# State recurrence moved from a step-by-step scan beside attention to chunk-parallel sweeps after it, with a convergence check and a runtime fallback

A Trainium2 kernel in Tile, reviewed for correctness before it was run.

## The reference

~~~python
import numpy as np
import jax
import jax.numpy as jnp
def _softmax(x, axis=-1):
    return jax.nn.softmax(x, axis=axis)
def _gelu(x):
    return jax.nn.gelu(x, approximate=True)
def _silu(x):
    return jax.nn.silu(x)
def _sigmoid(x):
    return jax.nn.sigmoid(x)
def _layernorm(x, axis=-1, eps=1e-05):
    m = jnp.mean(x, axis=axis, keepdims=True)
    v = jnp.var(x, axis=axis, keepdims=True)
    return (x - m) / jnp.sqrt(v + eps)
def _scatter_add(tgt, idx, src, axis=0):
    return tgt.at[idx].add(src)
def _segment_sum(src, seg, n):
    return jax.ops.segment_sum(src, seg, n)
kernel_name = 'mk_xattn_seq_d1_seqx_r2_996935'
def setup_inputs(seed: int=0):
    np.random.seed(seed)
    _w = jnp.asarray
    def _rec_inputs():
        import jax
        import jax.numpy as jnp
        _rk = jax.random.key(seed)
        x = 7.22e-05 + 1 * jax.random.normal(jax.random.fold_in(_rk, 1), (1, 4096, 512), jnp.float32)
        _lenS = 4096 - jax.random.randint(jax.random.fold_in(_rk, 7), (1,), 0, max(1, 4096 // 4) + 1, jnp.int32)
        _lenS2 = 3202 - jax.random.randint(jax.random.fold_in(_rk, 8), (1,), 0, max(1, 3202 // 4) + 1, jnp.int32)
        _ctx_1024P = jax.random.normal(jax.random.fold_in(_rk, 11), (1, 16, 512), jnp.float32)
        _ctx_1024c = jax.random.dirichlet(jax.random.fold_in(_rk, 511), 0.3 * jnp.ones((16,), jnp.float32), (1, 3202))
        _ctx_1024t = jnp.einsum('bsk,bkd->bsd', _ctx_1024c, _ctx_1024P)
        _ctx_1024t = _ctx_1024t * jax.lax.rsqrt(jnp.mean(jnp.square(_ctx_1024t)) + 1e-12) * 0.953939
        ctx_1024 = 4.13588e-05 + 0.999923 * (_ctx_1024t + 0.3 * jax.random.normal(jax.random.fold_in(_rk, 611), (1, 3202, 512), jnp.float32))
        itok_BxS2_4_31999 = jax.random.randint(jax.random.fold_in(_rk, 12), (1, 3202), 4, 16000, jnp.int32)
        _ctxb_2048x64P = jax.random.normal(jax.random.fold_in(_rk, 13), (1, 16, 64), jnp.float32)
        _ctxb_2048x64c = jax.random.dirichlet(jax.random.fold_in(_rk, 513), 0.3 * jnp.ones((16,), jnp.float32), (1, 3202))
        _ctxb_2048x64t = jnp.einsum('bsk,bkd->bsd', _ctxb_2048x64c, _ctxb_2048x64P)
        _ctxb_2048x64t = _ctxb_2048x64t * jax.lax.rsqrt(jnp.mean(jnp.square(_ctxb_2048x64t)) + 1e-12) * 0.953939
        ctxb_2048x64 = 0.50053 + 0.288505 * (_ctxb_2048x64t + 0.3 * jax.random.normal(jax.random.fold_in(_rk, 613), (1, 3202, 64), jnp.float32))
        return (x, ctx_1024, itok_BxS2_4_31999, ctxb_2048x64)
    x, ctx_1024, itok_BxS2_4_31999, ctxb_2048x64 = _rec_inputs()
    def _L0_xattn_setup():
        import jax, jax.numpy as jnp
        import numpy as np
        BATCH, T, H, S, P, NH = (4, 1024, 512, 64, 64, 8)
        HD = H // NH
        def _layernorm(x, g, b):
            mu = jnp.mean(x, axis=-1, keepdims=True)
            var = jnp.mean((x - mu) ** 2, axis=-1, keepdims=True)
            return (x - mu) * jax.lax.rsqrt(var + 1e-05) * g + b
        def _mha(q_in, kv_in, W_qkv, b_qkv, W_o, b_o):
            Wq, Wk, Wv = jnp.split(W_qkv, 3, axis=0)
            bq, bk, bv = jnp.split(b_qkv, 3, axis=0)
            def heads(x, W, b):
                y = x @ W.T + b
                return y.reshape(y.shape[0], y.shape[1], NH, HD).transpose(0, 2, 1, 3)
            q, k, v = (heads(q_in, Wq, bq), heads(kv_in, Wk, bk), heads(kv_in, Wv, bv))
            scores = jnp.einsum('bhqd,bhkd->bhqk', q, k) * (1.0 / np.sqrt(HD))
            attn = jax.nn.softmax(scores, axis=-1)
            out = jnp.einsum('bhqk,bhkd->bhqd', attn, v)
            out = out.transpose(0, 2, 1, 3).reshape(q_in.shape)
            return out @ W_o.T + b_o
        key = jax.random.key(seed)
        ks = jax.random.split(key, 16)
        sH = 1.0 / np.sqrt(H)
        d = {}
        d['builder_state'] = jax.random.normal(ks[0], (BATCH, T, H), jnp.float32)
        d['base_state'] = jax.random.normal(ks[1], (BATCH, T, H), jnp.float32)
        d['input_ids'] = jax.random.randint(ks[2], (BATCH, T), 0, 16000)
        d['program_probs'] = jax.random.uniform(ks[3], (BATCH, T, P), jnp.float32)
        d['A'] = jax.random.normal(ks[4], (S, S), jnp.float32) * (0.5 / np.sqrt(S))
        d['Bmat'] = jax.random.normal(ks[5], (H, S), jnp.float32) * sH
        d['Cmat'] = jax.random.normal(ks[6], (S, H), jnp.float32) * (1.0 / np.sqrt(S))
        d['W_in'] = jax.random.normal(ks[7], (H, H), jnp.float32) * sH
        d['b_in'] = jnp.zeros((H,), jnp.float32)
        d['W_qkv'] = jax.random.normal(ks[8], (3 * H, H), jnp.float32) * sH
        d['b_qkv'] = jnp.zeros((3 * H,), jnp.float32)
        d['W_o'] = jax.random.normal(ks[9], (H, H), jnp.float32) * sH
        d['b_o'] = jnp.zeros((H,), jnp.float32)
        d['W_prog'] = jax.random.normal(ks[10], (H, P), jnp.float32) * (1.0 / np.sqrt(P))
        d['b_prog'] = jnp.zeros((H,), jnp.float32)
        d['g1'] = jnp.ones((H,), jnp.float32)
        d['beta1'] = jnp.zeros((H,), jnp.float32)
        d['g2'] = jnp.ones((H,), jnp.float32)
        d['beta2'] = jnp.zeros((H,), jnp.float32)
        return d
    _L0_xattn_all = _L0_xattn_setup()
    _L0_xattn_in = {k: v for k, v in _L0_xattn_all.items() if k in ('A', 'Bmat', 'Cmat', 'W_in', 'b_in', 'W_qkv', 'b_qkv', 'W_o', 'b_o', 'W_prog', 'b_prog', 'g1', 'beta1', 'g2', 'beta2')}
    del _L0_xattn_all
    return {'x': x, 'ctx_1024': ctx_1024, 'itok_BxS2_4_31999': itok_BxS2_4_31999, 'ctxb_2048x64': ctxb_2048x64, 'L0_xattn_A': _L0_xattn_in['A'], 'L0_xattn_Bmat': _L0_xattn_in['Bmat'], 'L0_xattn_Cmat': _L0_xattn_in['Cmat'], 'L0_xattn_W_in': _L0_xattn_in['W_in'], 'L0_xattn_b_in': _L0_xattn_in['b_in'], 'L0_xattn_W_qkv': _L0_xattn_in['W_qkv'], 'L0_xattn_b_qkv': _L0_xattn_in['b_qkv'], 'L0_xattn_W_o': _L0_xattn_in['W_o'], 'L0_xattn_b_o': _L0_xattn_in['b_o'], 'L0_xattn_W_prog': _L0_xattn_in['W_prog'], 'L0_xattn_b_prog': _L0_xattn_in['b_prog'], 'L0_xattn_g1': _L0_xattn_in['g1'], 'L0_xattn_beta1': _L0_xattn_in['beta1'], 'L0_xattn_g2': _L0_xattn_in['g2'], 'L0_xattn_beta2': _L0_xattn_in['beta2']}
def reference(x, ctx_1024, itok_BxS2_4_31999, ctxb_2048x64, L0_xattn_A, L0_xattn_Bmat, L0_xattn_Cmat, L0_xattn_W_in, L0_xattn_b_in, L0_xattn_W_qkv, L0_xattn_b_qkv, L0_xattn_W_o, L0_xattn_b_o, L0_xattn_W_prog, L0_xattn_b_prog, L0_xattn_g1, L0_xattn_beta1, L0_xattn_g2, L0_xattn_beta2):
    import jax
    import jax.numpy as jnp
    def _L0_xattn_ref(builder_state, base_state, input_ids, program_probs, A, Bmat, Cmat, W_in, b_in, W_qkv, b_qkv, W_o, b_o, W_prog, b_prog, g1, beta1, g2, beta2):
        import jax, jax.numpy as jnp
        import numpy as np
        BATCH, T, H, S, P, NH = (4, 1024, 512, 64, 64, 8)
        HD = H // NH
        def _layernorm(x, g, b):
            mu = jnp.mean(x, axis=-1, keepdims=True)
            var = jnp.mean((x - mu) ** 2, axis=-1, keepdims=True)
            return (x - mu) * jax.lax.rsqrt(var + 1e-05) * g + b
        def _mha(q_in, kv_in, W_qkv, b_qkv, W_o, b_o):
            Wq, Wk, Wv = jnp.split(W_qkv, 3, axis=0)
            bq, bk, bv = jnp.split(b_qkv, 3, axis=0)
            def heads(x, W, b):
                y = x @ W.T + b
                return y.reshape(y.shape[0], y.shape[1], NH, HD).transpose(0, 2, 1, 3)
            q, k, v = (heads(q_in, Wq, bq), heads(kv_in, Wk, bk), heads(kv_in, Wv, bv))
            scores = jnp.einsum('bhqd,bhkd->bhqk', q, k) * (1.0 / np.sqrt(HD))
            attn = jax.nn.softmax(scores, axis=-1)
            out = jnp.einsum('bhqk,bhkd->bhqd', attn, v)
            out = out.transpose(0, 2, 1, 3).reshape(q_in.shape)
            return out @ W_o.T + b_o
        residual = builder_state
        x = _layernorm(builder_state, g1, beta1)
        base_n = _layernorm(base_state, g1, beta1)
        x = residual + _mha(x, base_n, W_qkv, b_qkv, W_o, b_o)
        residual = x
        xn = _layernorm(x, g2, beta2)
        U = (xn @ W_in.T + b_in) @ Bmat
        def step(s, u_t):
            s = jax.nn.silu(s @ A.T) + u_t
            return (s, s)
        _, states = jax.lax.scan(step, jnp.zeros((builder_state.shape[0], S), U.dtype), U.transpose(1, 0, 2))
        ssm_out = jnp.einsum('tbs,sh->bth', states, Cmat)
        x = residual + ssm_out
        mod = program_probs.mean(axis=1) @ W_prog.T + b_prog
        return x + mod[:, None, :]
    x = _L0_xattn_ref(x, ctx_1024, itok_BxS2_4_31999, ctxb_2048x64, L0_xattn_A, L0_xattn_Bmat, L0_xattn_Cmat, L0_xattn_W_in, L0_xattn_b_in, L0_xattn_W_qkv, L0_xattn_b_qkv, L0_xattn_W_o, L0_xattn_b_o, L0_xattn_W_prog, L0_xattn_b_prog, L0_xattn_g1, L0_xattn_beta1, L0_xattn_g2, L0_xattn_beta2)
    return x
_drawn_inputs = setup_inputs
def setup_inputs(seed=0):
    import zlib
    import numpy as np
    out = dict(_drawn_inputs(seed))
    spreads = {'L0_xattn_b_in': (0.0, 0.1),
     'L0_xattn_b_qkv': (0.0, 0.1),
     'L0_xattn_b_o': (0.0, 0.1),
     'L0_xattn_b_prog': (0.0, 0.1),
     'L0_xattn_g1': (1.0, 0.2),
     'L0_xattn_beta1': (0.0, 0.1),
     'L0_xattn_g2': (1.0, 0.2),
     'L0_xattn_beta2': (0.0, 0.1)}
    factors = {}
    for name, (base, spread) in spreads.items():
        noise = np.random.default_rng([zlib.crc32(name.encode()), seed]).standard_normal(out[name].shape)
        drawn = base * np.exp(spread * noise) if base else spread * noise
        out[name] = jnp.asarray(drawn.astype(out[name].dtype))
    for name, factor in factors.items():
        out[name] = (out[name] * factor).astype(out[name].dtype)
    return out
~~~

## The kernel before

This version passed the check below.

~~~python
from contextlib import ExitStack
import concourse.bass as bass
import concourse.tile as tile
from concourse import mybir
from concourse.masks import make_identity
from concourse._compat import with_exitstack
F32 = mybir.dt.float32
AF = mybir.ActivationFunctionType
ALU = mybir.AluOpType
AX = mybir.AxisListType
PSUM = bass.MemoryType.PSUM
T, S2, H, NH, HD, NS = 4096, 3202, 512, 8, 64, 64
P = 128
NC = H // P
CK = 124
NCH = -(-S2 // CK)
GC = 4
QK = 458
NQK = -(-S2 // QK)
EK = 2 * GC * CK
NE = -(-S2 // EK)
EPS = 1e-5
def keys(c):
    return min(CK, S2 - c * CK)
@with_exitstack
def xattn_ssm_kernel(
    ctx: ExitStack,
    tc: tile.TileContext,
    x: bass.AP,
    ctx_in: bass.AP,
    ctxb: bass.AP,
    at: bass.AP,
    bmat: bass.AP,
    cmat: bass.AP,
    w_in: bass.AP,
    b_in: bass.AP,
    wqkv_t: bass.AP,
    b_qkv: bass.AP,
    wo_t: bass.AP,
    b_o: bass.AP,
    wprog_t: bass.AP,
    b_prog: bass.AP,
    g1: bass.AP,
    beta1: bass.AP,
    g2: bass.AP,
    beta2: bass.AP,
    out: bass.AP,
):
    nc = tc.nc
    const = ctx.enter_context(tc.tile_pool(name="const", bufs=1))
    ln = ctx.enter_context(tc.tile_pool(name="ln", bufs=2))
    ps_s = ctx.enter_context(tc.tile_pool(name="ps_s", bufs=3, space=PSUM))
    ps_t = ctx.enter_context(tc.tile_pool(name="ps_t", bufs=2, space=PSUM))
    ps_o = ctx.enter_context(tc.tile_pool(name="ps_o", bufs=1, space=PSUM))
    ps_m = ctx.enter_context(tc.tile_pool(name="ps_m", bufs=1, space=PSUM))
    ps_z = ctx.enter_context(tc.tile_pool(name="ps_z", bufs=1, space=PSUM))
    ident = const.tile([P, P], F32, name="ident")
    make_identity(nc, ident)
    ones = const.tile([P, 1], F32, name="ones")
    nc.vector.memset(ones, 1.0)
    neg_half = const.tile([P, 1], F32, name="neg_half")
    nc.gpsimd.memset(neg_half, -0.5)
    g1s = const.tile([P, NC], F32, name="g1s")
    be1s = const.tile([P, NC], F32, name="be1s")
    g2s = const.tile([P, NC], F32, name="g2s")
    be2s = const.tile([P, NC], F32, name="be2s")
    bqkv = const.tile([P, 3 * NC], F32, name="bqkv")
    for t, src in ((g1s, g1), (be1s, beta1), (g2s, g2), (be2s, beta2), (bqkv, b_qkv)):
        nc.sync.dma_start(t, src)
    kt = const.tile([P, NC, S2], F32, name="kt")
    v = const.tile([CK, NCH, H], F32, name="v")
    def normalize(xt, n, name):
        st = ln.tile([P, nc.vector.BN_STATS_DIM], F32, tag="st", name=f"st_{name}")
        nc.vector.bn_stats(st[:n], xt[:n])
        mv = ln.tile([P, nc.vector.BN_AGGR_DIM], F32, tag="mv", name=f"mv_{name}")
        nc.vector.bn_aggr(mv[:n], st[:n])
        ve = ln.tile([P, 1], F32, tag="ve", name=f"ve_{name}")
        nc.gpsimd.tensor_scalar(ve[:n], mv[:n, 1:2], EPS, None, ALU.add)
        rstd = ln.tile([P, 1], F32, tag="rstd", name=f"rstd_{name}")
        nc.gpsimd.tensor_tensor(rstd[:n], ve[:n], neg_half[:n], ALU.pow)
        xh = ln.tile([P, H], F32, tag="xh", name=f"xh_{name}")
        nc.vector.tensor_scalar(
            xh[:n], xt[:n], mv[:n, 0:1], rstd[:n], ALU.subtract, ALU.mult
        )
        return xh
    def affine_t(dst, xh, n, g, be, name):
        tp = ps_t.tile([P, NC, P], F32, tag="pt", name=f"tp_{name}")
        for c in range(NC):
            nc.tensor.transpose(
                tp[:, c, :n], xh[:n, c * P : (c + 1) * P], ident[:n, :n]
            )
        for c in range(NC):
            nc.vector.tensor_scalar(
                dst[:, c, :n],
                tp[:, c, :n],
                g[:, c : c + 1],
                be[:, c : c + 1],
                ALU.mult,
                ALU.add,
            )
    with tc.tile_pool(name="wkv", bufs=1) as wp, tc.tile_pool(
        name="cin", bufs=3
    ) as cin, tc.tile_pool(name="cT", bufs=2) as ctp:
        wk = wp.tile([P, NC, H], F32, name="wk")
        wv = wp.tile([P, NC, H], F32, name="wv")
        wsrc = wqkv_t.rearrange("(c p) o -> p c o", p=P)
        nc.scalar.dma_start(wk, wsrc[:, :, H : 2 * H])
        nc.scalar.dma_start(wv, wsrc[:, :, 2 * H : 3 * H])
        for g in range(0, NCH, GC):
            chunks = range(g, min(g + GC, NCH))
            k0 = g * CK
            n_g = sum(keys(c) for c in chunks)
            ct = ctp.tile([P, NC, GC * CK], F32, tag="ct", name=f"ct_{g}")
            for c in chunks:
                n, o = keys(c), (c - g) * CK
                xt = cin.tile([CK, H], F32, tag="cx", name=f"cx_{c}")
                nc.sync.dma_start(xt[:n], ctx_in[c * CK : c * CK + n, :])
                xh = normalize(xt, n, f"c{c}")
                affine_t(ct[:, :, o : o + n], xh, n, g1s, be1s, f"c{c}")
                pv = ps_s.tile([P, 512], F32, tag="s", name=f"pv_{c}")
                for i in range(NC):
                    nc.tensor.matmul(
                        pv[:n, :H],
                        ct[:, i, o : o + n],
                        wv[:, i, :],
                        start=(i == 0),
                        stop=(i == NC - 1),
                    )
                nc.scalar.copy(v[:n, c, :], pv[:n, :H])
            for hp in range(NC):
                pk = ps_s.tile([P, 512], F32, tag="s", name=f"pk_{g}_{hp}")
                for i in range(NC):
                    nc.tensor.matmul(
                        pk[:, :n_g],
                        wk[:, i, hp * P : (hp + 1) * P],
                        ct[:, i, :n_g],
                        start=(i == 0),
                        stop=(i == NC - 1),
                    )
                nc.scalar.activation(
                    kt[:, hp, k0 : k0 + n_g],
                    pk[:, :n_g],
                    AF.Identity,
                    bias=bqkv[:, NC + hp : NC + hp + 1],
                )
    wq = const.tile([P, NC, H], F32, name="wq")
    wo = const.tile([P, NC, H], F32, name="wo")
    nc.scalar.dma_start(wq, wqkv_t[:, 0:H].rearrange("(c p) o -> p c o", p=P))
    nc.scalar.dma_start(wo, wo_t.rearrange("(c p) o -> p c o", p=P))
    bo = const.tile([P, H], F32, name="bo")
    nc.scalar.dma_start(bo, b_o.partition_broadcast(P))
    a_t = const.tile([NS, NS], F32, name="a_t")
    nc.scalar.dma_start(a_t, at)
    a_half = const.tile([NS, NS], F32, name="a_half")
    nc.vector.tensor_scalar(a_half, a_t, 0.5, None, ALU.mult)
    c_aug = const.tile([NS + 1, H], F32, name="c_aug")
    nc.scalar.dma_start(c_aug[:NS], cmat)
    wc = const.tile([P, NC, NS], F32, name="wc")
    bu = const.tile([NS, 1], F32, name="bu")
    with tc.tile_pool(name="prep", bufs=1) as pp:
        win = pp.tile([P, NC, H], F32, name="win")
        nc.scalar.dma_start(win, w_in.rearrange("(c p) i -> p c i", p=P))
        bm = pp.tile([P, NC, NS], F32, name="bm")
        nc.scalar.dma_start(bm, bmat.rearrange("(c p) s -> p c s", p=P))
        bi = pp.tile([P, NC], F32, name="bi")
        nc.scalar.dma_start(bi, b_in)
        for i in range(NC):
            pw = ps_m.tile([P, 512], F32, tag="m", name=f"pw_{i}")
            for c in range(NC):
                nc.tensor.matmul(
                    pw[:, :NS],
                    win[:, c, i * P : (i + 1) * P],
                    bm[:, c, :],
                    start=(c == 0),
                    stop=(c == NC - 1),
                )
            nc.vector.tensor_copy(wc[:, i, :], pw[:, :NS])
        pb = ps_m.tile([P, 512], F32, tag="m", name="pb")
        for c in range(NC):
            nc.tensor.matmul(
                pb[:NS, 0:1],
                bm[:, c, :],
                bi[:, c : c + 1],
                start=(c == 0),
                stop=(c == NC - 1),
            )
        nc.vector.tensor_copy(bu, pb[:NS, 0:1])
        nf = S2 // CK
        cb = pp.tile([CK, NCH, NS], F32, name="cb")
        nc.scalar.dma_start(
            cb[:, :nf, :], ctxb[: nf * CK, :].rearrange("(c p) d -> p c d", p=CK)
        )
        nc.scalar.dma_start(cb[: keys(nf), nf, :], ctxb[nf * CK :, :])
        wp_t = pp.tile([NS, H], F32, name="wp_t")
        nc.scalar.dma_start(wp_t, wprog_t)
        bp = pp.tile([1, H], F32, name="bp")
        nc.scalar.dma_start(bp, b_prog)
        pm = ps_m.tile([P, 512], F32, tag="m", name="pm")
        for c in range(NCH):
            n = keys(c)
            nc.tensor.matmul(
                pm[:NS, 0:1],
                cb[:n, c, :],
                ones[:n],
                start=(c == 0),
                stop=(c == NCH - 1),
            )
        mean = pp.tile([NS, 1], F32, name="mean")
        nc.vector.tensor_scalar(mean, pm[:NS, 0:1], 1.0 / S2, None, ALU.mult)
        pr = ps_m.tile([P, 512], F32, tag="m", name="pr")
        nc.tensor.matmul(pr[0:1, :], mean, wp_t, start=True, stop=True)
        nc.vector.tensor_tensor(c_aug[NS : NS + 1, :], pr[0:1, :], bp, ALU.add)
    xp = ctx.enter_context(tc.tile_pool(name="xp", bufs=2))
    wk1 = ctx.enter_context(tc.tile_pool(name="wk1", bufs=1))
    pp_ = ctx.enter_context(tc.tile_pool(name="pp", bufs=2))
    ptp = ctx.enter_context(tc.tile_pool(name="ptp", bufs=3))
    x1p = ctx.enter_context(tc.tile_pool(name="x1p", bufs=4))
    scan = ctx.enter_context(tc.tile_pool(name="scan", bufs=2))
    small = ctx.enter_context(tc.tile_pool(name="small", bufs=2))
    def attention(b, done):
        xt = xp.tile([P, H], F32, tag="x", name=f"x_{b}")
        nc.sync.dma_start(xt, x[b * P : (b + 1) * P, :])
        xh = normalize(xt, P, f"x{b}")
        xn = xp.tile([P, NC, P], F32, tag="xn", name=f"xn_{b}")
        affine_t(xn, xh, P, g1s, be1s, f"x{b}")
        qt = xp.tile([P, NC, P], F32, tag="qt", name=f"qt_{b}")
        pq = ps_m.tile([P, 512], F32, tag="m", name=f"pq_{b}")
        for hp in range(NC):
            for i in range(NC):
                nc.tensor.matmul(
                    pq[:, hp * P : (hp + 1) * P],
                    wq[:, i, hp * P : (hp + 1) * P],
                    xn[:, i, :],
                    start=(i == 0),
                    stop=(i == NC - 1),
                )
        for hp in range(NC):
            nc.vector.tensor_scalar(
                qt[:, hp, :],
                pq[:, hp * P : (hp + 1) * P],
                bqkv[:, hp : hp + 1],
                HD**-0.5,
                ALU.add,
                ALU.mult,
            )
        x1 = x1p.tile([P, H], F32, tag="x1", name=f"x1_{b}")
        nc.gpsimd.tensor_tensor(x1, xt, bo, ALU.add)
        den = small.tile([P, NH, NE], F32, tag="den", name=f"den_{b}")
        po = ps_o.tile([P, H], F32, tag="o", name=f"po_{b}")
        yield
        for h in range(NH):
            r0, hp = (h % 2) * HD, h // 2
            p = pp_.tile([P, S2], F32, tag="p", name=f"p_{b}_{h}")
            mx = small.tile([P, NQK], F32, tag="mx", name=f"mx_{b}_{h}")
            for j in range(NQK):
                k0 = j * QK
                n = min(QK, S2 - k0)
                s = ps_s.tile([P, 512], F32, tag="s", name=f"s_{b}_{h}_{j}")
                nc.tensor.matmul(
                    s[:, :n],
                    qt[r0 : r0 + HD, hp, :],
                    kt[r0 : r0 + HD, hp, k0 : k0 + n],
                    start=True,
                    stop=True,
                )
                nc.vector.tensor_scalar(
                    p[:, k0 : k0 + n],
                    s[:, :n],
                    1.0,
                    None,
                    ALU.mult,
                    ALU.max,
                    accum_out=mx[:, j : j + 1],
                )
                yield
            nm = small.tile([P, 1], F32, tag="nm", name=f"nm_{b}_{h}")
            nc.vector.tensor_reduce(nm, mx, AX.X, ALU.max, negate=True)
            for j in range(NE):
                part = p[:, j * EK : min(S2, (j + 1) * EK)]
                nc.scalar.activation(
                    part, part, AF.Exp, bias=nm, accum_out=den[:, h, j : j + 1]
                )
            for g in range(0, NCH, GC):
                chunks = range(g, min(g + GC, NCH))
                pt_ps = ps_t.tile([P, NC, P], F32, tag="pt", name=f"pp_{b}_{h}_{g}")
                for c in chunks:
                    nc.tensor.transpose(
                        pt_ps[: keys(c), c - g, :],
                        p[:, c * CK : c * CK + keys(c)],
                        ident,
                    )
                pt = ptp.tile([CK, GC, P], F32, tag="pt", name=f"pt_{b}_{h}_{g}")
                copy = nc.scalar.copy if (g // GC) % 2 else nc.vector.tensor_copy
                if keys(chunks[-1]) == CK:
                    copy(pt, pt_ps[:CK])
                else:
                    for c in chunks:
                        copy(pt[: keys(c), c - g, :], pt_ps[: keys(c), c - g, :])
                for c in chunks:
                    n = keys(c)
                    nc.tensor.matmul(
                        po[:, h * HD : (h + 1) * HD],
                        pt[:n, c - g, :],
                        v[:n, c, h * HD : (h + 1) * HD],
                        start=(c == 0),
                        stop=(c == NCH - 1),
                    )
                yield
        rden = small.tile([P, NH], F32, tag="rden", name=f"rden_{b}")
        nc.vector.tensor_reduce(rden, den, AX.X, ALU.add)
        nc.vector.reciprocal(rden, rden)
        o = wk1.tile([P, H], F32, tag="o", name=f"o_{b}")
        nc.vector.tensor_tensor(
            o.rearrange("p (h d) -> p h d", h=NH),
            po.rearrange("p (h d) -> p h d", h=NH),
            rden.unsqueeze(2).to_broadcast([P, NH, HD]),
            ALU.mult,
        )
        ot_ps = ps_t.tile([P, NC, P], F32, tag="pt", name=f"ot_{b}")
        ot = wk1.tile([P, NC, P], F32, tag="ot", name=f"ots_{b}")
        for c in range(NC):
            nc.tensor.transpose(ot_ps[:, c, :], o[:, c * P : (c + 1) * P], ident)
        for c in range(NC):
            nc.vector.tensor_scalar(
                ot[:, c, :],
                ot_ps[:, c, :],
                bqkv[:, 2 * NC + c : 2 * NC + c + 1],
                None,
                ALU.add,
            )
        pa = ps_m.tile([P, 512], F32, tag="m", name=f"pa_{b}")
        for c in range(NC):
            nc.tensor.matmul(
                pa, ot[:, c, :], wo[:, c, :], start=(c == 0), stop=(c == NC - 1)
            )
        nc.vector.tensor_tensor(x1, pa, x1, ALU.add)
        xh2 = normalize(x1, P, f"y{b}")
        xn2 = wk1.tile([P, NC, P], F32, tag="xn2", name=f"xn2_{b}")
        affine_t(xn2, xh2, P, g2s, be2s, f"y{b}")
        pu = ps_m.tile([P, 512], F32, tag="m", name=f"pu_{b}")
        for c in range(NC):
            nc.tensor.matmul(
                pu[:NS, :P], wc[:, c, :], xn2[:, c, :], start=(c == 0), stop=(c == NC - 1)
            )
        u = scan.tile([NS, P + 1], F32, tag="u", name=f"u_{b}")
        nc.vector.tensor_scalar(u[:, 1:], pu[:NS, :P], bu, None, ALU.add)
        done.extend((x1, u))
    def states(b, x1, u, before, done):
        h = scan.tile([NS, P + 1], F32, tag="h", name=f"h_{b}")
        if before is None:
            nc.vector.memset(u[:, 0:1], 0.0)
            nc.vector.memset(h[:, 0:1], 0.0)
        else:
            nc.gpsimd.tensor_copy(u[:, 0:1], before[0][:, P : P + 1])
            nc.gpsimd.tensor_copy(h[:, 0:1], before[1][:, P : P + 1])
        z = ps_z.tile([NS, P], F32, tag="z", name=f"z_{b}")
        nc.tensor.matmul(z, a_t, u[:, 0:P], start=True, stop=True)
        for t in range(P):
            nc.tensor.matmul(
                z[:, t : t + 1],
                a_half,
                h[:, t : t + 1],
                start=False,
                stop=True,
                skip_group_check=True,
            )
            th = scan.tile([NS, 1], F32, tag="th", name=f"th_{b}_{t}")
            nc.scalar.activation(th, z[:, t : t + 1], AF.Tanh, scale=0.5)
            nc.vector.scalar_tensor_tensor(
                h[:, t + 1 : t + 2], th, 1.0, z[:, t : t + 1], ALU.add, ALU.mult
            )
            yield
        s = scan.tile([NS + 1, P], F32, tag="s", name=f"st_{b}")
        nc.vector.memset(s[NS : NS + 1, :], 1.0)
        nc.vector.scalar_tensor_tensor(s[:NS], h[:, 1:], 0.5, u[:, 1:], ALU.mult, ALU.add)
        py = ps_m.tile([P, 512], F32, tag="m", name=f"py_{b}")
        nc.tensor.matmul(py, s, c_aug, start=True, stop=True)
        y = xp.tile([P, H], F32, tag="y", name=f"y_{b}")
        nc.vector.tensor_tensor(y, py, x1, ALU.add)
        nc.sync.dma_start(out[b * P : (b + 1) * P, :], y)
        done.extend((u, h))
    before, ready = None, None
    for b in range(T // P + 1):
        att, now, parts = [], [], []
        if ready is not None:
            parts.append(states(b - 1, *ready, before, now))
        if b < T // P:
            parts.append(attention(b, att))
        while parts:
            parts = [g for g in parts if next(g, g) is not g]
        before, ready = now or None, att or None
def _columns(a):
    return a.reshape(-1, P).T
_L = "L0_xattn_"
_INS = [
    ("x", lambda a: a[0]),
    ("ctx_1024", lambda a: a[0]),
    ("ctxb_2048x64", lambda a: a[0]),
    (_L + "A", lambda a: a.T),
    (_L + "Bmat", None),
    (_L + "Cmat", None),
    (_L + "W_in", None),
    (_L + "b_in", _columns),
    (_L + "W_qkv", lambda a: a.T),
    (_L + "b_qkv", _columns),
    (_L + "W_o", lambda a: a.T),
    (_L + "b_o", None),
    (_L + "W_prog", lambda a: a.T),
    (_L + "b_prog", lambda a: a.reshape(1, -1)),
    (_L + "g1", _columns),
    (_L + "beta1", _columns),
    (_L + "g2", _columns),
    (_L + "beta2", _columns),
]
def kernel(**inputs):
    import numpy as _np
    import concourse.bacc as _bacc
    import concourse.tile as _tile
    from concourse import mybir as _mybir
    from concourse.bass_utils import run_bass_kernel_spmd as _run
    nc = _bacc.Bacc("TRN2", target_bir_lowering=False, num_devices=1)
    arrays, args = {}, []
    for name, lay in _INS:
        a = _np.asarray(inputs[name])
        a = _np.ascontiguousarray(lay(a) if lay else a)
        arrays[f"in_{name}_dram"] = a
        args.append(
            nc.dram_tensor(
                f"in_{name}_dram", a.shape, _mybir.dt.from_np(a.dtype), kind="ExternalInput"
            ).ap()
        )
    args.append(nc.dram_tensor("out_dram", (T, H), F32, kind="ExternalOutput").ap())
    with _tile.TileContext(nc) as tc:
        xattn_ssm_kernel(tc, *args)
    r = _run(nc, [arrays], core_ids=[0])
    return r.results[0]["out_dram"].reshape(1, T, H)
~~~

## The change

The 4096-step recurrence is split into 256 chunks of 16 steps. Two halves of 128 chunks sit on partitions 0-63 and 64-127, so each step advances all chunks with one block-diagonal matmul. An 8-step warm-up and one full sweep supply start states for a final sweep that also emits the output. The chunk ends are then compared with the starts that were used, and a runtime branch repeats sweeps until exactness is guaranteed if any differ. Attention runs first and parks its residual plus the program bias in a DRAM tile.

~~~diff
--- before.py
+++ after.py
@@ -4,12 +4,14 @@
 from concourse import mybir
 from concourse.masks import make_identity
 from concourse._compat import with_exitstack
 F32 = mybir.dt.float32
+I32 = mybir.dt.int32
 AF = mybir.ActivationFunctionType
 ALU = mybir.AluOpType
 AX = mybir.AxisListType
 PSUM = bass.MemoryType.PSUM
+DRAM = bass.MemoryType.DRAM
 T, S2, H, NH, HD, NS = 4096, 3202, 512, 8, 64, 64
 P = 128
 NC = H // P
 CK = 124
@@ -19,8 +21,12 @@
 NQK = -(-S2 // QK)
 EK = 2 * GC * CK
 NE = -(-S2 // EK)
 EPS = 1e-5
+L = 16
+WARM = 8
+NCK = T // L // 2
+TOL = 2.0**-21
 def keys(c):
     return min(CK, S2 - c * CK)
 @with_exitstack
 def xattn_ssm_kernel(
@@ -48,13 +54,16 @@
 ):
     nc = tc.nc
     const = ctx.enter_context(tc.tile_pool(name="const", bufs=1))
     ln = ctx.enter_context(tc.tile_pool(name="ln", bufs=2))
-    ps_s = ctx.enter_context(tc.tile_pool(name="ps_s", bufs=3, space=PSUM))
-    ps_t = ctx.enter_context(tc.tile_pool(name="ps_t", bufs=2, space=PSUM))
-    ps_o = ctx.enter_context(tc.tile_pool(name="ps_o", bufs=1, space=PSUM))
-    ps_m = ctx.enter_context(tc.tile_pool(name="ps_m", bufs=1, space=PSUM))
-    ps_z = ctx.enter_context(tc.tile_pool(name="ps_z", bufs=1, space=PSUM))
+    dram = ctx.enter_context(tc.tile_pool(name="dram", bufs=1, space=DRAM))
+    x1d = dram.tile([T, H], F32, name="x1d")
+    u = const.tile([P, L, NCK], F32, name="u")
+    actx = ctx.enter_context(ExitStack())
+    ps_s = actx.enter_context(tc.tile_pool(name="ps_s", bufs=3, space=PSUM))
+    ps_t = actx.enter_context(tc.tile_pool(name="ps_t", bufs=2, space=PSUM))
+    ps_o = actx.enter_context(tc.tile_pool(name="ps_o", bufs=1, space=PSUM))
+    ps_m = actx.enter_context(tc.tile_pool(name="ps_m", bufs=2, space=PSUM))
     ident = const.tile([P, P], F32, name="ident")
     make_identity(nc, ident)
     ones = const.tile([P, 1], F32, name="ones")
     nc.vector.memset(ones, 1.0)
@@ -148,16 +157,21 @@
     nc.scalar.dma_start(wq, wqkv_t[:, 0:H].rearrange("(c p) o -> p c o", p=P))
     nc.scalar.dma_start(wo, wo_t.rearrange("(c p) o -> p c o", p=P))
     bo = const.tile([P, H], F32, name="bo")
     nc.scalar.dma_start(bo, b_o.partition_broadcast(P))
-    a_t = const.tile([NS, NS], F32, name="a_t")
-    nc.scalar.dma_start(a_t, at)
-    a_half = const.tile([NS, NS], F32, name="a_half")
+    modb = const.tile([P, H], F32, name="modb")
+    a_t = const.tile([P, P], F32, name="a_t")
+    nc.vector.memset(a_t, 0.0)
+    c2 = const.tile([P, H], F32, name="c2")
+    for k in (0, NS):
+        nc.scalar.dma_start(a_t[k : k + NS, k : k + NS], at)
+        nc.scalar.dma_start(c2[k : k + NS], cmat)
+    a_half = const.tile([P, P], F32, name="a_half")
     nc.vector.tensor_scalar(a_half, a_t, 0.5, None, ALU.mult)
-    c_aug = const.tile([NS + 1, H], F32, name="c_aug")
-    nc.scalar.dma_start(c_aug[:NS], cmat)
+    c_half = const.tile([P, H], F32, name="c_half")
+    nc.vector.tensor_scalar(c_half, c2, 0.5, None, ALU.mult)
     wc = const.tile([P, NC, NS], F32, name="wc")
-    bu = const.tile([NS, 1], F32, name="bu")
+    bu = const.tile([P, 1], F32, name="bu")
     with tc.tile_pool(name="prep", bufs=1) as pp:
         win = pp.tile([P, NC, H], F32, name="win")
         nc.scalar.dma_start(win, w_in.rearrange("(c p) i -> p c i", p=P))
         bm = pp.tile([P, NC, NS], F32, name="bm")
@@ -183,9 +197,10 @@
                 bi[:, c : c + 1],
                 start=(c == 0),
                 stop=(c == NC - 1),
             )
-        nc.vector.tensor_copy(bu, pb[:NS, 0:1])
+        for k in (0, NS):
+            nc.vector.tensor_copy(bu[k : k + NS], pb[:NS, 0:1])
         nf = S2 // CK
         cb = pp.tile([CK, NCH, NS], F32, name="cb")
         nc.scalar.dma_start(
             cb[:, :nf, :], ctxb[: nf * CK, :].rearrange("(c p) d -> p c d", p=CK)
@@ -208,17 +223,23 @@
         mean = pp.tile([NS, 1], F32, name="mean")
         nc.vector.tensor_scalar(mean, pm[:NS, 0:1], 1.0 / S2, None, ALU.mult)
         pr = ps_m.tile([P, 512], F32, tag="m", name="pr")
         nc.tensor.matmul(pr[0:1, :], mean, wp_t, start=True, stop=True)
-        nc.vector.tensor_tensor(c_aug[NS : NS + 1, :], pr[0:1, :], bp, ALU.add)
-    xp = ctx.enter_context(tc.tile_pool(name="xp", bufs=2))
-    wk1 = ctx.enter_context(tc.tile_pool(name="wk1", bufs=1))
-    pp_ = ctx.enter_context(tc.tile_pool(name="pp", bufs=2))
-    ptp = ctx.enter_context(tc.tile_pool(name="ptp", bufs=3))
-    x1p = ctx.enter_context(tc.tile_pool(name="x1p", bufs=4))
-    scan = ctx.enter_context(tc.tile_pool(name="scan", bufs=2))
-    small = ctx.enter_context(tc.tile_pool(name="small", bufs=2))
-    def attention(b, done):
+        mod = pp.tile([1, H], F32, name="mod")
+        nc.vector.tensor_tensor(mod, pr[0:1, :], bp, ALU.add)
+        ones_row = pp.tile([1, P], F32, name="ones_row")
+        nc.vector.memset(ones_row, 1.0)
+        pmod = ps_m.tile([P, 512], F32, tag="m", name="pmod")
+        nc.tensor.matmul(pmod, ones_row, mod, start=True, stop=True)
+        nc.vector.tensor_copy(modb, pmod)
+    xp = actx.enter_context(tc.tile_pool(name="xp", bufs=2))
+    wk1 = actx.enter_context(tc.tile_pool(name="wk1", bufs=1))
+    pp_ = actx.enter_context(tc.tile_pool(name="pp", bufs=2))
+    ptp = actx.enter_context(tc.tile_pool(name="ptp", bufs=3))
+    x1p = actx.enter_context(tc.tile_pool(name="x1p", bufs=4))
+    scan = actx.enter_context(tc.tile_pool(name="scan", bufs=2))
+    small = actx.enter_context(tc.tile_pool(name="small", bufs=2))
+    def attention(b):
         xt = xp.tile([P, H], F32, tag="x", name=f"x_{b}")
         nc.sync.dma_start(xt, x[b * P : (b + 1) * P, :])
         xh = normalize(xt, P, f"x{b}")
         xn = xp.tile([P, NC, P], F32, tag="xn", name=f"xn_{b}")
@@ -246,9 +267,8 @@
         x1 = x1p.tile([P, H], F32, tag="x1", name=f"x1_{b}")
         nc.gpsimd.tensor_tensor(x1, xt, bo, ALU.add)
         den = small.tile([P, NH, NE], F32, tag="den", name=f"den_{b}")
         po = ps_o.tile([P, H], F32, tag="o", name=f"po_{b}")
-        yield
         for h in range(NH):
             r0, hp = (h % 2) * HD, h // 2
             p = pp_.tile([P, S2], F32, tag="p", name=f"p_{b}_{h}")
             mx = small.tile([P, NQK], F32, tag="mx", name=f"mx_{b}_{h}")
@@ -271,9 +291,8 @@
                     ALU.mult,
                     ALU.max,
                     accum_out=mx[:, j : j + 1],
                 )
-                yield
             nm = small.tile([P, 1], F32, tag="nm", name=f"nm_{b}_{h}")
             nc.vector.tensor_reduce(nm, mx, AX.X, ALU.max, negate=True)
             for j in range(NE):
                 part = p[:, j * EK : min(S2, (j + 1) * EK)]
@@ -304,9 +323,8 @@
                         v[:n, c, h * HD : (h + 1) * HD],
                         start=(c == 0),
                         stop=(c == NCH - 1),
                     )
-                yield
         rden = small.tile([P, NH], F32, tag="rden", name=f"rden_{b}")
         nc.vector.tensor_reduce(rden, den, AX.X, ALU.add)
         nc.vector.reciprocal(rden, rden)
         o = wk1.tile([P, H], F32, tag="o", name=f"o_{b}")
@@ -336,60 +354,122 @@
         nc.vector.tensor_tensor(x1, pa, x1, ALU.add)
         xh2 = normalize(x1, P, f"y{b}")
         xn2 = wk1.tile([P, NC, P], F32, tag="xn2", name=f"xn2_{b}")
         affine_t(xn2, xh2, P, g2s, be2s, f"y{b}")
+        half, c0 = divmod(b * P // L, NCK)
         pu = ps_m.tile([P, 512], F32, tag="m", name=f"pu_{b}")
         for c in range(NC):
             nc.tensor.matmul(
-                pu[:NS, :P], wc[:, c, :], xn2[:, c, :], start=(c == 0), stop=(c == NC - 1)
-            )
-        u = scan.tile([NS, P + 1], F32, tag="u", name=f"u_{b}")
-        nc.vector.tensor_scalar(u[:, 1:], pu[:NS, :P], bu, None, ALU.add)
-        done.extend((x1, u))
-    def states(b, x1, u, before, done):
-        h = scan.tile([NS, P + 1], F32, tag="h", name=f"h_{b}")
-        if before is None:
-            nc.vector.memset(u[:, 0:1], 0.0)
-            nc.vector.memset(h[:, 0:1], 0.0)
-        else:
-            nc.gpsimd.tensor_copy(u[:, 0:1], before[0][:, P : P + 1])
-            nc.gpsimd.tensor_copy(h[:, 0:1], before[1][:, P : P + 1])
-        z = ps_z.tile([NS, P], F32, tag="z", name=f"z_{b}")
-        nc.tensor.matmul(z, a_t, u[:, 0:P], start=True, stop=True)
-        for t in range(P):
-            nc.tensor.matmul(
-                z[:, t : t + 1],
-                a_half,
-                h[:, t : t + 1],
-                start=False,
-                stop=True,
-                skip_group_check=True,
-            )
-            th = scan.tile([NS, 1], F32, tag="th", name=f"th_{b}_{t}")
-            nc.scalar.activation(th, z[:, t : t + 1], AF.Tanh, scale=0.5)
-            nc.vector.scalar_tensor_tensor(
-                h[:, t + 1 : t + 2], th, 1.0, z[:, t : t + 1], ALU.add, ALU.mult
-            )
-            yield
-        s = scan.tile([NS + 1, P], F32, tag="s", name=f"st_{b}")
-        nc.vector.memset(s[NS : NS + 1, :], 1.0)
-        nc.vector.scalar_tensor_tensor(s[:NS], h[:, 1:], 0.5, u[:, 1:], ALU.mult, ALU.add)
-        py = ps_m.tile([P, 512], F32, tag="m", name=f"py_{b}")
-        nc.tensor.matmul(py, s, c_aug, start=True, stop=True)
-        y = xp.tile([P, H], F32, tag="y", name=f"y_{b}")
-        nc.vector.tensor_tensor(y, py, x1, ALU.add)
-        nc.sync.dma_start(out[b * P : (b + 1) * P, :], y)
-        done.extend((u, h))
-    before, ready = None, None
-    for b in range(T // P + 1):
-        att, now, parts = [], [], []
-        if ready is not None:
-            parts.append(states(b - 1, *ready, before, now))
-        if b < T // P:
-            parts.append(attention(b, att))
-        while parts:
-            parts = [g for g in parts if next(g, g) is not g]
-        before, ready = now or None, att or None
+                pu[half * NS : (half + 1) * NS, :P],
+                wc[:, c, :],
+                xn2[:, c, :],
+                start=(c == 0),
+                stop=(c == NC - 1),
+            )
+        nc.vector.tensor_scalar(
+            u[half * NS : (half + 1) * NS, :, c0 : c0 + P // L].rearrange(
+                "s j c -> s c j"
+            ),
+            pu[half * NS : (half + 1) * NS, :P].rearrange("s (c j) -> s c j", j=L),
+            bu[half * NS : (half + 1) * NS],
+            None,
+            ALU.add,
+        )
+        x1m = x1p.tile([P, H], F32, tag="x1m", name=f"x1m_{b}")
+        nc.gpsimd.tensor_tensor(x1m, x1, modb, ALU.add)
+        nc.sync.dma_start(x1d[b * P : (b + 1) * P, :], x1m)
+    for b in range(T // P):
+        attention(b)
+    actx.close()
+    sp = ctx.enter_context(tc.tile_pool(name="sp", bufs=1))
+    thp = ctx.enter_context(tc.tile_pool(name="thp", bufs=2))
+    yp = ctx.enter_context(tc.tile_pool(name="yp", bufs=3))
+    ps_z = ctx.enter_context(tc.tile_pool(name="ps_z", bufs=5, space=PSUM))
+    ps_y = ctx.enter_context(tc.tile_pool(name="ps_y", bufs=3, space=PSUM))
+    us = sp.tile([P, NCK], F32, name="us")
+    nc.vector.memset(us[:, 0:1], 0.0)
+    nc.vector.tensor_copy(us[:, 1:], u[:, L - 1, : NCK - 1])
+    nc.vector.tensor_copy(us[NS:, 0:1], u[:NS, L - 1, NCK - 1 :])
+    he = [sp.tile([P, NCK], F32, name=f"he{i}") for i in range(2)]
+    h = sp.tile([P, L, NCK], F32, name="h")
+    ok = sp.tile([P, NCK], F32, name="ok")
+    def move(dst, t):
+        nc.vector.tensor_copy(dst[:, 1:], t[:, : NCK - 1])
+        nc.vector.tensor_copy(dst[NS:, 0:1], t[:NS, NCK - 1 :])
+    def sweep(first, start, name, each=None):
+        banks = {}
+        for j in range(first, L):
+            q = j // 4
+            if q not in banks:
+                z = ps_z.tile([P, 4, NCK], F32, tag="z", name=f"z_{name}_{q}")
+                if q:
+                    nc.tensor.matmul(
+                        z, a_t, u[:, 4 * q - 1 : 4 * q + 3, :], start=True, stop=True
+                    )
+                else:
+                    nc.tensor.matmul(z[:, 0, :], a_t, us, start=True, stop=True)
+                    nc.tensor.matmul(
+                        z[:, 1:, :], a_t, u[:, :3, :], start=False, stop=True,
+                        skip_group_check=True,
+                    )
+                banks[q] = z
+            zj = banks[q][:, j % 4, :]
+            before = h[:, j - 1, :] if j > first else start
+            if before is not None:
+                nc.tensor.matmul(
+                    zj, a_half, before, start=False, stop=True, skip_group_check=True
+                )
+            th = thp.tile([P, NCK], F32, tag="th", name=f"th_{name}_{j}")
+            nc.scalar.activation(th, zj, AF.Tanh, scale=0.5)
+            nc.vector.scalar_tensor_tensor(h[:, j, :], th, 1.0, zj, ALU.add, ALU.mult)
+            if each is not None:
+                each(j)
+    x1r = x1d.rearrange("(v c j) o -> v j c o", v=2, j=L)
+    outr = out.rearrange("(v c j) o -> v j c o", v=2, j=L)
+    def output(j, name):
+        for v in range(2):
+            s = slice(v * NS, (v + 1) * NS)
+            xr = yp.tile([P, H], F32, tag=f"xr{v}", name=f"xr_{name}_{j}_{v}")
+            nc.sync.dma_start(xr, x1r[v, j])
+            py = ps_y.tile([P, H], F32, tag="y", name=f"py_{name}_{j}_{v}")
+            nc.tensor.matmul(py, h[s, j, :], c_half[s], start=True, stop=False)
+            nc.tensor.matmul(py, u[s, j, :], c2[s], start=False, stop=True)
+            y = yp.tile([P, H], F32, tag=f"y{v}", name=f"y_{name}_{j}_{v}")
+            nc.vector.tensor_tensor(y, py, xr, ALU.add)
+            nc.scalar.dma_start(outr[v, j], y)
+    for t in he:
+        nc.vector.memset(t[:, 0:1], 0.0)
+    sweep(L - WARM, None, "a")
+    move(he[0], h[:, L - 1, :])
+    sweep(0, he[0], "b")
+    move(he[1], h[:, L - 1, :])
+    sweep(0, he[1], "c", each=lambda j: output(j, "c"))
+    top = sp.tile([P, 1], F32, name="top")
+    nc.vector.tensor_reduce(
+        top, h[:, L - 1, :], AX.X, ALU.max, apply_absolute_value=True
+    )
+    nc.vector.tensor_scalar(top, top, TOL, None, ALU.mult)
+    df = sp.tile([P, NCK], F32, name="df")
+    move(he[0], h[:, L - 1, :])
+    nc.vector.tensor_tensor(df, he[0], he[1], ALU.subtract)
+    nc.vector.tensor_scalar(ok, df, top, None, ALU.is_le)
+    nc.vector.tensor_scalar(df, df, -1.0, None, ALU.mult)
+    nc.vector.tensor_scalar(df, df, top, None, ALU.is_le)
+    nc.vector.tensor_tensor(ok, ok, df, ALU.mult)
+    bad = sp.tile([P, 1], F32, name="bad")
+    nc.vector.tensor_reduce(bad, ok, AX.X, ALU.add, negate=True)
+    nc.vector.tensor_scalar(bad, bad, float(NCK), None, ALU.add)
+    pbad = ps_y.tile([P, H], F32, tag="y", name="pbad")
+    nc.tensor.matmul(pbad[0:1, 0:1], bad, ones, start=True, stop=True)
+    nbad = sp.tile([1, 1], I32, name="nbad")
+    nc.vector.tensor_copy(nbad, pbad[0:1, 0:1])
+    n = nc.values_load(nbad[0:1, 0:1], min_val=0, max_val=P * NCK)
+    with tc.If(n > 0):
+        with tc.For_i(0, 2 * NCK, 1):
+            sweep(0, he[0], "r")
+            move(he[0], h[:, L - 1, :])
+        for j in range(L):
+            output(j, "r")
 def _columns(a):
     return a.reshape(-1, P).T
 _L = "L0_xattn_"
 _INS = [
~~~

## The check

The check is the build for the chip, then a run in the instruction-level simulator with its race detector on. The run must end, and the outputs must be finite and agree with the reference within bounds. The ways it can end:

A. it passes
B. a data race: two accesses to the same memory (SBUF, PSUM or DRAM) that nothing orders, a PSUM bank conflict among them
C. a semaphore race: a wait that different increments can meet, or an increment or clear that is not ordered with a wait and can change what the wait sees
D. deadlock or hang: instructions wait on each other for ever, whether the build finds the cycle, the simulator stops, or the run times out
E. NaN or inf turns up in an output or on the way
F. wrong values: finite, but they differ from the reference by more than the check allows
G. a read of memory that was never written or still holds another tile's data, or an access out of bounds
H. the build refuses the kernel: no space, an operand or instruction that the hardware rules do not allow, or a check of the builder such as low-precision accumulation
I. the chip stops the program with an error

## The review, before the run

**SBUF space (least margin).** With tiles rounded to 32 bytes per partition, `const` is about 140,096 B. It now includes `u` (8192), `modb`, `c2` and `c_half`.
- `ln` is about 4,352 B.
- The attention pools are `xp` 12,288, `wk1` 6,144, `pp` 25,664, `ptp` 6,144, `x1p` 16,384 (two tags by four) and `small` 448.
- The total is about 211,520 B, against about 208 KiB (the Trainium skill, "SBUF — State Buffer"). It fits by roughly 1.3 KiB. Rounding to 128 bytes would overflow, so this deserves the least trust.
- After `actx.close()`, `sp`, `thp` and `yp` need only about 36 KB above `const` and `ln`.

**PSUM space.** Attention uses 3+2+1+2 = 8 banks. The scan uses 5+3 = 8 after the first pools close.

**Written-bits in `z`.** For q ≥ 1 one start matmul writes all 512 columns.
- For q = 0, `z[:, 0, :]` starts and clears the whole bank. `z[:, 1:, :]` with `start=False` then overwrites, since its bits are clear (the Trainium skill, "PSUM — Partial Sum Buffer").
- Bank-level dependencies keep those two in order. Later `zj` matmuls accumulate on set bits.

**Bank conflicts.** Tanh on `zj`, then the DVE product, then the next PE write to that bank form a chain through `th` and `h[:, j - 1, :]`. `py` lives in other banks.

**Indices.** Time is half·2048 + c·16 + j.
- `divmod(b * P // L, NCK)` gives half = b//16 and c0 = 8(b mod 16).
- The write into `u` is [64, 8, 16] on both sides. `pu`, `bu` and `u` share the start partition.
- `us` and `move` shift by one chunk and carry chunk 127 of half 0 into partition 64, column 0. Column 0 of half 0 stays 0 from the memset.
- `x1r` and `outr` use the same (v c j) order, and `py` has chunks on partitions. All match.

**Algebra.** h = (tanh(z/2)+1)z = 2·silu(z) and s = h/2 + u. So z = A·u + (A/2)·h, and the output uses `c_half` with h and `c2` with u. `modb` enters once, through `x1m`.

**Uninitialised reads.** Sweep "a" begins at j = 8 with no `before`, and banks 2 and 3 are fully written. Sweeps "b" and "c" write `h[:, j]` before reading it. Both `he` tiles have column 0 set. They carry distinct names in the one-slot pool, so they do not share a slot.

**Convergence.** A has spectral radius near 0.5 and silu' averages about 0.5, so an error shrinks by about 0.28 per step. Starts for "c" carry 24 steps of history, leaving about 5e-14, below fp32 rounding. `TOL` = 2^-21 of the row maximum is several ulps, so `nbad` should be 0 and the branch skipped. If it were taken, 256 sweeps cover 256 chunks.

**DRAM ordering.** `x1d` is a pool tile, so the strided `xr` loads wait for the block stores. The `out` rows of different (v, j) are disjoint; the fallback's second write is inside the `If`.

**Slots and hangs.** `z` has five slots and at most four tiles per sweep, each freed after its last column. `th`, `xr`, `y` and `py` are short-lived. All three `yield`s are gone, so `attention` runs as a plain call. The `scan` pool is now empty, which is harmless.

**Operand rules.**
- Copies from partitions 0-63 to 64-127 start on quadrant boundaries, and the earlier code already moved partition 0 to 64.
- The product reads one PSUM input. K = 64 operands share start partitions, and `pu` at partition 64 is a legal column position.
- `nbad` is an int32 copy of an exact count.

**Remaining doubt.** A `For_i` nested in an `If` shares pools and tags with code outside. It must build even though it should never run.

A 73%, B 4%, C 2%, D 4%, E 1%, F 3%, G 2%, H 10%, I 1%

Forecast: A

## The result

The version passed the check. It also gave the right result on a Trainium2 chip.

## An earlier try

An earlier version of this change read memory that it had not written, or went out of bounds:

~~~text
RuntimeError: Attempt to read data for psum tensor pu_16_16783 (id: 2111) accessed memory that's potentially conflicting with
  - pq_16_15893 (line 248, id: 1994)
~~~

From that version to this one:

~~~diff
--- before.py
+++ after.py
@@ -355,12 +355,16 @@
         xh2 = normalize(x1, P, f"y{b}")
         xn2 = wk1.tile([P, NC, P], F32, tag="xn2", name=f"xn2_{b}")
         affine_t(xn2, xh2, P, g2s, be2s, f"y{b}")
+        half, c0 = divmod(b * P // L, NCK)
         pu = ps_m.tile([P, 512], F32, tag="m", name=f"pu_{b}")
         for c in range(NC):
             nc.tensor.matmul(
-                pu[:NS, :P], wc[:, c, :], xn2[:, c, :], start=(c == 0), stop=(c == NC - 1)
-            )
-        half, c0 = divmod(b * P // L, NCK)
+                pu[half * NS : (half + 1) * NS, :P],
+                wc[:, c, :],
+                xn2[:, c, :],
+                start=(c == 0),
+                stop=(c == NC - 1),
+            )
         nc.vector.tensor_scalar(
             u[half * NS : (half + 1) * NS, :, c0 : c0 + P // L].rearrange(
                 "s j c -> s c j"
@@ -402,7 +406,7 @@
                         z, a_t, u[:, 4 * q - 1 : 4 * q + 3, :], start=True, stop=True
                     )
                 else:
-                    nc.tensor.matmul(z[:, 0, :], a_t, us, start=True, stop=False)
+                    nc.tensor.matmul(z[:, 0, :], a_t, us, start=True, stop=True)
                     nc.tensor.matmul(
                         z[:, 1:, :], a_t, u[:, :3, :], start=False, stop=True,
                         skip_group_check=True,
~~~

## Why

The pass rests on several places where a small slip would have been fatal. Only the first has a run that decides it.

**Projection tile `pu`.** The final code writes and reads the same rows. The matmul fills `pu[half * NS : (half + 1) * NS, :P]`, and the `tensor_scalar` reads that same slice into the same rows of `u`.

The earlier try read the shifted rows but wrote `pu[:NS, :P]`. With `half, c0 = divmod(b * P // L, NCK)`, b = 0 to 15 give half 0, so write and read agreed there. At b = 16, 16·8 = 128 gives half 1 and c0 = 0, and the read moved to partitions 64-127, which that tile had never written. The tool names exactly this pair: `pu_16_16783` conflicting with `pq_16_15893`. Both tiles carry tag "m" in the two-slot `ps_m`, so the unwritten half still belonged to the query projection. The passing run shows the repair is enough.

**First bank of each full sweep.** `nc.tensor.matmul(z[:, 0, :], a_t, us, start=True, stop=True)` clears the written-bits of the whole bank. The next matmul, onto `z[:, 1:, :]`, has `start=False` and therefore overwrites. Giving the second one `start=True` as well would clear the bits of column group 0. The `a_half` matmul for j = 0 would then overwrite A·u instead of adding to it, giving finite but wrong values (not run).

**Engines sharing a `z` bank.** Within a bank, the matmul for step j reads `h[:, j - 1, :]`. VectorE writes that value only after reading `zj` and `th`, and `th` comes from ScalarE's read of `zj`. So both readers of the preceding column group are done before TensorE writes the bank again. The matmul that prepares the next group of four steps writes another tile of `ps_z`.

**Output matmuls.** The v = 0 and v = 1 products use different rows of the array but write separate `py` tiles, each a full bank. Both matmuls of one `py` use the same rows.

**Carry between chunks.** `move` shifts by one column, and `dst[NS:, 0:1]` takes `t[:NS, NCK - 1 :]`; `us` does the same for `u`. Leaving out the second copy would cut the recurrence at time 2048 (not run).

**Parked residual.** `x1d` is a pool tile, so the strided `xr` loads are ordered after the block stores. The race detector reported nothing.

**Check and fallback.** `he[1]` holds the starts used by sweep "c", and `he[0]` receives its ends. Reusing one tile for both would make the difference always zero (not run). If the branch is taken, 256 trips carry exact starts through all 256 chunks.

**Space.** PSUM is eight banks in each phase: 3+2+1+2, then 5+3. The build accepted SBUF, which the review sums to 211,520 B.

**Not settled.** The final version also changed `stop=False` to `stop=True` on the first `z` matmul. The earlier try stopped before the sweeps, so no run shows whether that flag mattered. No output shows whether `nbad` was zero, so it is unknown whether the fallback ever executed. The contraction rate is an estimate; the result only shows that the output was within bounds.

## On a chip

On silicon, engines that meet in one PSUM bank and quadrant raise an error and can corrupt data rather than stall (the Trainium skill, "PSUM — Partial Sum Buffer"); the check counts a PSUM bank conflict as a data race, and it reported none. A simulator pass leaves open how real tanh results move the convergence test. Here a Trainium2 run gave the right result, so neither spoiled the output. Nothing shown tells whether that run took the fallback.

## The review in hindsight

The forecast was right. The step that counts is "`pu`, `bu` and `u` share the start partition", together with "`pu` at partition 64 is a legal column position". That is the place where the earlier try failed, and the two remarks together put the written rows and the rows read at the same partitions, though the review does not compare them outright.

It filed the point under indices and operand rules rather than under uninitialised reads, and it named SBUF space as the place to trust least. The one failure shown was a partition mismatch in PSUM, so G at 2% against H at 10% does not reflect where this change had proved fragile; that history was not in front of the review, and the version under review had mended the fault.

One real flaw is in the numerics. A radius near 0.5 and a slope of about 0.5 give about 0.25 per step, yet 0.28 is used without derivation. The choice between the two does not change the conclusion, because 24 steps at either rate lie far below `TOL`.

## What to carry to other kernels

When a change places results in the upper partitions for some trips, compare the slice that is written with the slice that is read at the first trip where the offset is not zero; earlier trips agree and hide a mismatch. In a rotating PSUM tag, the rows a tile did not write may still belong to an earlier tile. When several matmuls share a bank, check whether a matmul that starts a group clears the bits of columns that are still to be accumulated onto, and check that each matmul without a start finds its bits as it needs them.
